# A change to a kernel

A Trainium2 kernel in Tile. Each change is traced through the code before it is run; then its result is given, and at the end why.

## The inputs

From the reference program:

~~~python
kernel_name = 'mk_gps_d1_gnn_r16_3d0857'
~~~

The reference program's inputs, by name, type and shape:

~~~text
x: float32 [3125, 256]
src: int32 [100000]
dst: int32 [100000]
edge_attr_3: float32 [100000, 3]
L0_gnn_W1: float32 [256, 259]
L0_gnn_b1: float32 [256]
L0_gnn_W2: float32 [256, 512]
L0_mix_Wq: float32 [4, 256, 256]
L0_mix_Wk: float32 [4, 256, 256]
L0_mix_Wv: float32 [4, 256, 256]
L0_mix_Wo: float32 [4, 256, 256]
L0_mix_bo: float32 [4, 256]
L0_mix_ln1_g: float32 [4, 256]
L0_mix_ln1_b: float32 [4, 256]
L0_mix_W1: float32 [4, 256, 1024]
L0_mix_b1: float32 [4, 1024]
L0_mix_W2: float32 [4, 1024, 256]
L0_mix_b2: float32 [4, 256]
L0_mix_ln2_g: float32 [4, 256]
L0_mix_ln2_b: float32 [4, 256]
L0_ffn_gate_w: float32 [256, 16]
L0_ffn_gate_b: float32 [16]
L0_ffn_w1: float32 [16, 256, 512]
L0_ffn_b1: float32 [16, 512]
L0_ffn_w2: float32 [16, 512, 256]
L0_ffn_b2: float32 [16, 256]
L0_ffn_gamma: float32 [256]
L0_ffn_beta: float32 [256]
~~~

## The kernel

This version passes the check below. Parts that the changes do not touch are left out, as marked.

~~~python
from contextlib import ExitStack
import concourse.bass as bass
import concourse.tile as tile
from concourse import mybir
from concourse.masks import make_identity
from concourse._compat import with_exitstack
F32 = mybir.dt.float32
I32 = mybir.dt.int32
AF = mybir.ActivationFunctionType
ALU = mybir.AluOpType
AX = mybir.AxisListType
PSUM = bass.MemoryType.PSUM
DRAM = bass.MemoryType.DRAM
N = 3125
D = 256
P = 128
TP = 125
NT = N // TP
KC = D // P
NE = 100000
NCH = (NE + P - 1) // P
G = 4
NTAB = 4
ROWS = 26 * P
DEPTH = 4
HEADS = 8
DH = D // HEADS
FF = 1024
# ... lines 29 to 38 stand in the diff
    return [range(i, min(i + size, n)) for i in range(0, n, size)]
@with_exitstack
def gps_layer(ctx: ExitStack, tc: tile.TileContext, a, out):
    nc = tc.nc
    def cols(t0, n=1):
        return slice(t0 * TP, (t0 + n) * TP)
    consts = ctx.enter_context(tc.tile_pool(name="consts", bufs=1))
    psum = ctx.enter_context(tc.tile_pool(name="psum", bufs=4, space=PSUM))
    ident = consts.tile([P, P], F32, name="ident")
    make_identity(nc, ident)
    xm = consts.tile([TP, NT, D], F32, name="xm")
    mv = consts.tile([TP, NT, 2], F32, name="mv")
    rstd = consts.tile([TP, NT], F32, name="rstd")
    def mm_tile(name):
        return psum.tile([P, 512], F32, tag="mm", name=name)
    def stats(pool, src, t):
        st = pool.tile([TP, 6], F32, tag="bnst", name="bnst", bufs=3)
        nc.vector.bn_stats(st, src)
        nc.vector.bn_aggr(mv[:, t, :], st)
    def finish_stats():
        nc.vector.tensor_scalar(rstd, mv[:, :, 1], EPS, None, op0=ALU.add)
        nc.scalar.activation(rstd, rstd, AF.Sqrt)
        nc.vector.reciprocal(rstd, rstd)
    def normalize(dst, src, t):
        nc.vector.tensor_scalar(dst, src, mv[:, t, 0:1], rstd[:, t:t + 1],
                                op0=ALU.subtract, op1=ALU.mult)
    def transposed(src, n, name):
        ps = mm_tile(name).rearrange("p (c m) -> p c m", c=KC)
        for c in range(KC):
            for i in range(n):
                nc.tensor.transpose(ps[:, c, i * TP:(i + 1) * TP], src[:, i, c * P:(c + 1) * P],
                                    ident[:TP, :TP])
        return ps[:, :, :n * TP]
    with ExitStack() as ph:
        big = ph.enter_context(tc.tile_pool(name="big", bufs=1))
        wts = ph.enter_context(tc.tile_pool(name="wts", bufs=1))
        tmp = ph.enter_context(tc.tile_pool(name="tmp", bufs=2))
        edge = ph.enter_context(tc.tile_pool(name="edge", bufs=2))
        dram = ph.enter_context(tc.tile_pool(name="dram", bufs=1, space=DRAM))
        xnT = big.tile([P, KC, N], F32, name="xnT")
        hT = big.tile([P, KC, N], F32, name="hT")
        kb = big.tile([P, NT * D], F32, name="kb")
        ks = kb[:TP].rearrange("p (t d) -> p t d", d=D)
        gTs = kb.rearrange("p (b f m) -> p b f m", b=2, f=NF)
        lnp = consts.tile([P, DEPTH, 4, KC], F32, name="lnp")
        ffb = consts.tile([P, DEPTH, NF], F32, name="ffb")
        ones = consts.tile([TP, 1], F32, name="ones")
        nc.vector.memset(ones, 1.0)
        bmask = consts.tile([P, P], F32, name="bmask")
        nc.vector.memset(bmask, 0.0)
        for h in range(P // DH):
            nc.vector.memset(bmask[h * DH:(h + 1) * DH, h * DH:(h + 1) * DH], 1.0)
        src_i = edge.tile([P, NCH], I32, name="src_i", bufs=1)
        dst_i = edge.tile([P, NCH], I32, name="dst_i", bufs=1)
        dst_f = edge.tile([P, NCH], F32, name="dst_f", bufs=1)
        spare = edge.tile([P, 1], F32, name="spare", bufs=1)
        before = edge.tile([P, P], F32, name="before", bufs=1)
        zero = edge.tile([P, 512], F32, name="zero", bufs=1)
        w1h = edge.tile([P, KC, D], F32, name="w1h", bufs=1)
        w1w = edge.tile([3, D], F32, name="w1w", bufs=1)
        b1 = edge.tile([TP, D], F32, name="b1", bufs=1)
        proj = dram.tile([N, D], F32, name="proj")
        tabs = [dram.tile([ROWS, D], F32, name=f"tab{i}") for i in range(NTAB)]
        xv = a["x"].rearrange("(t p) d -> p t d", p=TP)
        for r in groups(NT, 5):
            nc.sync.dma_start(xm[:, r[0]:r[-1] + 1, :], xv[:, r[0]:r[-1] + 1, :])
        nc.sync.dma_start(w1h, a["gnn_W1h"].rearrange("(c p) n -> p c n", p=P))
        nc.sync.dma_start(w1w, a["gnn_W1w"])
        nc.sync.dma_start(b1, rows_bcast(a["gnn_b1"], TP))
        last = NE % P
        for dst, main, tail in ((src_i, "src_main", "src_tail"), (dst_i, "dst_main", "dst_tail")):
            nc.sync.dma_start(dst[:, :NCH - 1], a[main])
            nc.sync.dma_start(dst[:last, NCH - 1:], a[tail])
        nc.sync.dma_start(lnp, a["mix_ln"])
        nc.sync.dma_start(ffb, a["mix_b1"])
        nc.vector.memset(zero, 0.0)
        for t in tabs:
            v = t.rearrange("(p r) d -> p (r d)", p=P).rearrange("p (k m) -> p k m", m=512)
            nc.sync.dma_start(v, zero[:, None, :].to_broadcast([P, v.shape[1], 512]))
        wk = wvq = wo = w1 = w2 = None
        def load_attn(l):
            nonlocal wk, wvq
            wk = wts.tile([P, KC, D], F32, name="wk")
            wvq = wts.tile([P, KC, 2 * D], F32, name="wvq")
            nc.sync.dma_start(wk, a["mix_Wk"][l].rearrange("(c p) n -> p c n", p=P))
            nc.sync.dma_start(wvq, a["mix_Wvq"][l].rearrange("(c p) n -> p c n", p=P))
        def load_rest(l):
            nonlocal wo, w1, w2
            wo = wts.tile([P, KC, D], F32, name="wo")
            w1 = wts.tile([P, KC, FF], F32, name="w1")
            w2 = wts.tile([P, NF, D], F32, name="w2")
            nc.sync.dma_start(wo, a["mix_Wo"][l].rearrange("(c p) n -> p c n", p=P))
            nc.sync.dma_start(w1, a["mix_W1"][l].rearrange("(c p) n -> p c n", p=P))
            nc.sync.dma_start(w2, a["mix_W2"][l].rearrange("(c p) n -> p c n", p=P))
        load_attn(0)
        nc.gpsimd.iota(spare, pattern=[[0, 1]], base=N, channel_multiplier=1,
                       allow_small_or_imprecise_dtypes=True)
        nc.vector.memset(before, 1.0)
        nc.gpsimd.affine_select(out=before, in_=before, compare_op=ALU.is_gt, fill=0.0, base=0,
                                pattern=[[-1, P]], channel_multiplier=1)
        nc.vector.tensor_copy(dst_f[:, :NCH - 1], dst_i[:, :NCH - 1])
        nc.vector.tensor_copy(dst_f[:last, NCH - 1:], dst_i[:last, NCH - 1:])
        for t in range(NT):
            stats(tmp, xm[:, t, :], t)
        finish_stats()
        for r in groups(NT, 2):
            t0, n = r[0], len(r)
            for t in r:
                normalize(xm[:, t, :], xm[:, t, :], t)
            ps = transposed(xm[:, t0:t0 + n, :], n, "xnT_ps")
            nc.scalar.copy(xnT[:, :, cols(t0, n)], ps)
            pp = mm_tile("proj_ps")[:TP].rearrange("p (i d) -> p i d", d=D)
            for i, t in enumerate(r):
                for c in range(KC):
                    nc.tensor.matmul(pp[:, i, :], xnT[:, c, cols(t)], w1h[:, c, :],
                                     start=(c == 0), stop=(c == KC - 1))
            pj = tmp.tile([TP, 2, D], F32, tag="xh", name="pj")
            nc.vector.tensor_add(pj[:, :n, :], pp[:, :n, :],
                                 b1[:, None, :].to_broadcast([TP, n, D]))
            nc.sync.dma_start(proj[t0 * TP:(t0 + n) * TP, :].rearrange("(i p) d -> p i d", p=TP),
                              pj[:, :n, :])
            for t in r:
                stats(tmp, xm[:, t, :], t)
        ps_w = ph.enter_context(tc.tile_pool(name="ps_w", bufs=1, space=PSUM))
        ps_s = ph.enter_context(tc.tile_pool(name="ps_s", bufs=2, space=PSUM))
        edge_groups = groups(NCH, G)
        def load_group(r):
            e0, e1 = r[0] * P, min((r[-1] + 1) * P, NE)
            gat = edge.tile([P, G, D], F32, name="gat", bufs=3)
            ea = edge.tile([3, G * P], F32, name="ea")
            drow = edge.tile([P, G * P], I32, name="drow")
            nc.sync.dma_start(ea[:, :e1 - e0], a["eaT"][:, e0:e1])
            nc.sync.dma_start(drow[:, :e1 - e0], rows_bcast(a["dst"][e0:e1], P))
            for j, c in enumerate(r):
                n = min(P, NE - c * P)
                nc.gpsimd.indirect_dma_start(
                    out=gat[:n, j, :], out_offset=None, in_=proj,
                    in_offset=bass.IndirectOffsetOnAxis(ap=src_i[:n, c:c + 1], axis=0))
            return gat, ea, drow
        def edges():
            ahead = load_group(edge_groups[0])
            for g, r in enumerate(edge_groups):
                gat, ea, drow = ahead
                if g + 1 < len(edge_groups):
                    ahead = load_group(edge_groups[g + 1])
                same = edge.tile([P, G, P], F32, name="same")
                scr = edge.tile([P, P], F32, name="scr")
                cnt = edge.tile([P, G], F32, name="cnt")
                idx = edge.tile([P, G], I32, name="idx", bufs=3)
                tgt = edge.tile([P, G], F32, name="tgt")
                sizes = [min(P, NE - c * P) for c in r]
                for j, c in enumerate(r):
                    n = sizes[j]
                    dr = drow[:n, j * P:j * P + n]
                    nc.vector.tensor_scalar(same[:n, j, :n], dr, dst_f[:n, c:c + 1], None,
                                            op0=ALU.is_equal)
                    nc.vector.scalar_tensor_tensor(scr[:n, :n], dr, dst_f[:n, c:c + 1],
                                                   before[:n, :n], op0=ALU.is_equal,
                                                   op1=ALU.mult, accum_out=cnt[:n, j:j + 1])
                runs = [(0, sizes.count(P), P)] + [(j, j + 1, n) for j, n in enumerate(sizes) if n < P]
                for j0, j1, n in runs:
                    if j1 > j0:
                        dc = dst_f[:n, r[0] + j0:r[0] + j1]
                        cn, tg = cnt[:n, j0:j1], tgt[:n, j0:j1]
                        nc.vector.tensor_scalar(tg, dc, -1.0, spare[:n], op0=ALU.mult, op1=ALU.add)
                        nc.vector.scalar_tensor_tensor(tg, cn, 0.0, tg, op0=ALU.is_gt, op1=ALU.mult)
                        nc.vector.tensor_add(idx[:n, j0:j1], tg, dc)
                for j0 in range(0, len(r), 2):
# ... lines 207 to 215 left out
                    osb = edge.tile([P, 2, D], F32, name="osb", bufs=4)
                    for j, w in spans:
# ... lines 218 to 222 left out
                        nc.scalar.activation(msg[:n, o:o + w, :], msg[:n, o:o + w, :], AF.Relu)
# ... lines 224 to 226 left out
                        nc.scalar.copy(osb[:n, o:o + w, :], pq[:n, o:o + w, :])
                        for k in range(w):
                            nc.gpsimd.indirect_dma_start(
                                out=tabs[r[j + k] % NTAB],
                                out_offset=bass.IndirectOffsetOnAxis(ap=idx[:n, j + k:j + k + 1], axis=0),
                                in_=osb[:n, o + k, :], in_offset=None, compute_op=ALU.add)
                yield
        ps_c = ph.enter_context(tc.tile_pool(name="ps_c", bufs=1, space=PSUM))
        scale = float(DH) ** -0.25
        def mixer():
            load_rest(0)
            for l in range(DEPTH):
                finish_stats()
                bo = wts.tile([TP, D], F32, name="bo")
                b2 = wts.tile([TP, D], F32, name="b2")
                nc.sync.dma_start(bo, rows_bcast(a["mix_bo"][l], TP))
                nc.sync.dma_start(b2, rows_bcast(a["mix_b2"][l], TP))
                kmx = tmp.tile([TP, 2, D], F32, name="kmx", bufs=1)
                for r in groups(NT, 2):
                    t0, n = r[0], len(r)
                    xh = tmp.tile([TP, 2, D], F32, tag="xh", name="xh")
                    for i, t in enumerate(r):
                        normalize(xh[:, i, :], xm[:, t, :], t)
                    ps = transposed(xh, n, "hT_ps")
                    affine(hT[:, :, cols(t0, n)], ps, l, 0)
                    kp = mm_tile("k_ps")[:TP].rearrange("p (i d) -> p i d", d=D)
                    for i, t in enumerate(r):
                        for c in range(KC):
                            nc.tensor.matmul(kp[:, i, :], hT[:, c, cols(t)], wk[:, c, :],
                                             start=(c == 0), stop=(c == KC - 1))
                    nc.scalar.copy(ks[:, t0:t0 + n, :], kp[:, :n, :])
                    if t0 == 0:
# ... lines 259 to 264 left out
                kcol = tmp.tile([P, KC], F32, name="kcol", bufs=1)
                nc.vector.tensor_reduce(kcol, ps, axis=AX.X, op=ALU.max)
                ps = mm_tile("kmb_ps")[:TP, :D]
                for c in range(KC):
                    nc.tensor.transpose(ps[:, c * P:(c + 1) * P],
                                        kcol[:, c:c + 1].to_broadcast([P, TP]), ident)
                kmb = tmp.tile([TP, D], F32, name="kmb", bufs=1)
                nc.vector.tensor_copy(kmb, ps)
                cps = ps_c.tile([P, 512], F32, name="cps")
                for r in groups(NT, 2):
                    t0, n = r[0], len(r)
                    kt = ks[:, t0:t0 + n, :]
                    nc.vector.tensor_sub(kt, kt, kmb[:, None, :].to_broadcast([TP, n, D]))
                    nc.scalar.activation(kt, kt, AF.Exp, scale=scale)
                    vs = tmp.tile([TP, 2, D], F32, name="vs")
                    qs = tmp.tile([TP, 2, D], F32, name="qs")
                    qm = tmp.tile([TP, 2, HEADS], F32, name="qm")
                    for i, t in enumerate(r):
                        ps = mm_tile("vq_ps")[:TP]
                        for c in range(KC):
                            nc.tensor.matmul(ps, hT[:, c, cols(t)], wvq[:, c, :],
                                             start=(c == 0), stop=(c == KC - 1))
                        nc.scalar.copy(vs[:, i, :], ps[:, :D])
                        qv = ps[:, D:].rearrange("p (h d) -> p h d", d=DH)
                        nc.vector.tensor_reduce(qm[:, i, :], qv, axis=AX.X, op=ALU.max)
                        nc.vector.tensor_sub(qs[:, i, :].rearrange("p (h d) -> p h d", d=DH), qv,
                                             qm[:, i, :, None].to_broadcast([TP, HEADS, DH]))
                    for i, t in enumerate(r):
                        for c in range(KC):
                            fc = slice(c * P, (c + 1) * P)
                            nc.tensor.matmul(cps[:, fc], vs[:, i, fc], ks[:, t, fc],
                                             start=(t == 0 and c == 0), stop=False)
                            nc.tensor.matmul(cps[:, D + c:D + c + 1], ks[:, t, fc], ones,
                                             start=False, stop=(t == NT - 1 and c == KC - 1))
                    qf = qs[:, :n, :].rearrange("p i (h d) -> p (i h) d", d=DH)
                    nc.scalar.activation(qs[:, :n, :], qs[:, :n, :], AF.Exp, scale=scale)
                    qr = tmp.tile([TP, 2 * HEADS], F32, name="qr")
                    nc.vector.tensor_reduce(qr[:, :n * HEADS], qf, axis=AX.X, op=ALU.add)
                    nc.vector.reciprocal(qr[:, :n * HEADS], qr[:, :n * HEADS])
                    nc.vector.tensor_mul(qf, qf, qr[:, :n * HEADS, None].to_broadcast([TP, n * HEADS, DH]))
                    ps = transposed(qs, n, "qT_ps")
                    nc.scalar.copy(hT[:, :, cols(t0, n)], ps)
                    xs = xm[:, t0:t0 + n, :]
                    nc.vector.tensor_add(xs, xs, bo[:, None, :].to_broadcast([TP, n, D]))
# ... lines 309 to 311 left out
                ctxT = tmp.tile([P, KC, P], F32, name="ctxT", bufs=1)
                ksr = tmp.tile([P, KC], F32, name="ksr", bufs=1)
                nc.vector.tensor_mul(ctxT, cps[:, :D].rearrange("p (c d) -> p c d", c=KC),
                                     bmask[:, None, :].to_broadcast([P, KC, P]))
                nc.vector.reciprocal(ksr, cps[:, D:D + KC])
                mps = mm_tile("m_ps").rearrange("p (c d) -> p c d", c=KC)
                mo = tmp.tile([P, KC, D], F32, name="mo", bufs=1)
                for c in range(KC):
                    nc.tensor.matmul(mps[:, c, :], ctxT[:, c, :], wo[:, c, :], start=True, stop=True)
                    nc.vector.tensor_scalar(mo[:, c, :], mps[:, c, :], ksr[:, c:c + 1], None, op0=ALU.mult)
                for r in groups(NT, 2):
                    t0, n = r[0], len(r)
                    ps = mm_tile("y_ps")[:TP].rearrange("p (i d) -> p i d", d=D)
                    for i, t in enumerate(r):
                        for c in range(KC):
                            nc.tensor.matmul(ps[:, i, :], hT[:, c, cols(t)], mo[:, c, :],
                                             start=(c == 0), stop=(c == KC - 1))
                    xs = xm[:, t0:t0 + n, :]
                    nc.vector.tensor_add(xs, xs, ps[:, :n, :])
                    for t in r:
                        stats(tmp, xm[:, t, :], t)
                    yield
                finish_stats()
                def second(b, r):
                    for q in groups(len(r), 2):
                        n = len(q)
                        ps = mm_tile("f2_ps")[:TP].rearrange("p (i d) -> p i d", d=D)
                        for i, o in enumerate(q):
                            for f in range(NF):
                                nc.tensor.matmul(ps[:, i, :], gTs[:, b % 2, f, o * TP:(o + 1) * TP],
                                                 w2[:, f, :], start=(f == 0), stop=(f == NF - 1))
                        xs = xm[:, r[q[0]]:r[q[-1]] + 1, :]
                        nc.vector.tensor_add(xs, xs, ps[:, :n, :])
                        if l + 1 < DEPTH:
                            for o in q:
                                stats(tmp, xm[:, r[o], :], r[o])
                blocks = groups(NT, FB)
                for b, r in enumerate(blocks):
                    for q in groups(len(r), 2):
                        t0, n = r[q[0]], len(q)
                        xh = tmp.tile([TP, 2, D], F32, tag="xh", name="xh2")
                        for i in range(n):
                            normalize(xh[:, i, :], xm[:, t0 + i, :], t0 + i)
                        ps = transposed(xh, n, "h2T_ps")
                        affine(hT[:, :, cols(t0, n)], ps, l, 2)
                    xs = xm[:, r[0]:r[-1] + 1, :]
                    nc.vector.tensor_add(xs, xs, b2[:, None, :].to_broadcast([TP, len(r), D]))
                    m = len(r) * TP
                    for f in range(NF):
                        ps = mm_tile("f1_ps")[:, :m]
                        for c in range(KC):
                            nc.tensor.matmul(ps, w1[:, c, f * P:(f + 1) * P], hT[:, c, cols(r[0], len(r))],
                                             start=(c == 0), stop=(c == KC - 1))
                        nc.scalar.activation(gTs[:, b % 2, f, :m], ps, AF.Gelu, bias=ffb[:, l, f:f + 1])
                    if b > 0:
                        second(b - 1, blocks[b - 1])
                    yield
                second(len(blocks) - 1, blocks[-1])
                if l + 1 < DEPTH:
                    load_rest(l + 1)
                yield
        def affine(dst, ps, l, which):
            nc.scalar.activation(dst[:, 0, :], ps[:, 0, :], AF.Identity,
                                 scale=lnp[:, l, which, 0:1], bias=lnp[:, l, which + 1, 0:1])
            nc.vector.tensor_scalar(dst[:, 1, :], ps[:, 1, :], lnp[:, l, which, 1:2],
                                    lnp[:, l, which + 1, 1:2], op0=ALU.mult, op1=ALU.add)
        steps_m = DEPTH * (3 * len(groups(NT, 2)) + len(groups(NT, FB)) + 1)
        m, e = mixer(), edges()
        done = 0
        for i in range(steps_m):
            next(m)
            want = (i + 1) * len(edge_groups) // steps_m
            for _ in range(want - done):
                next(e)
            done = want
        for _ in m:
            pass
        for _ in e:
            pass
        w2g = wts.tile([P, 2 * KC, D], F32, tag="wvq", name="w2g")
        nc.sync.dma_start(w2g, a["gnn_W2"].rearrange("(c p) n -> p c n", p=P))
        ss = tmp.tile([TP, NT], F32, name="ss", bufs=1)
        tv = [t[:N, :].rearrange("(t p) d -> p t d", p=TP) for t in tabs]
        size = NTAB * 2 * D
        hTf = hT[:TP].rearrange("p c m -> p (c m)")
        parts = [hTf[:, k * size:(k + 1) * size].rearrange("p (k i d) -> p k i d", k=NTAB, d=D)
                 for k in range(KC * N // size)]
        for g, r in enumerate(groups(NT, 2)):
            t0, n = r[0], len(r)
            part = parts[g % len(parts)]
            for k in range(NTAB):
                nc.sync.dma_start(part[:, k, :n, :], tv[k][:, t0:t0 + n, :])
            half = NTAB // 2
            while half:
                nc.vector.tensor_add(part[:, :half, :n, :], part[:, :half, :n, :],
                                     part[:, half:2 * half, :n, :])
                half //= 2
            hn = tmp.tile([P, KC, 2 * TP], F32, tag="qs", name="hn")
            nc.scalar.copy(hn[:, :, :n * TP], transposed(part[:, 0], n, "hnT_ps"))
            ps = mm_tile("h_ps")[:TP].rearrange("p (i d) -> p i d", d=D)
            for i, t in enumerate(r):
                for c in range(KC):
                    nc.tensor.matmul(ps[:, i, :], xnT[:, c, cols(t)], w2g[:, c, :],
                                     start=(c == 0), stop=False)
                for c in range(KC):
                    nc.tensor.matmul(ps[:, i, :], hn[:, c, i * TP:(i + 1) * TP], w2g[:, KC + c, :],
                                     start=False, stop=(c == KC - 1))
            hl = ks[:, t0:t0 + n, :]
            nc.scalar.activation(hl, ps[:, :n, :], AF.Relu)
            for t in r:
                sq = tmp.tile([TP, D], F32, tag="xh", name="sq")
                nc.vector.scalar_tensor_tensor(sq, ks[:, t, :], 1.0, ks[:, t, :], op0=ALU.mult,
                                               op1=ALU.mult, accum_out=ss[:, t:t + 1])
        nc.scalar.activation(ss, ss, AF.Sqrt)
        nc.vector.tensor_scalar(ss, ss, 1e-12, None, op0=ALU.max)
        nc.vector.reciprocal(ss, ss)
        for r in groups(NT, 2):
            t0, n = r[0], len(r)
            xr = tmp.tile([TP, 2, D], F32, tag="vs", name="xr")
            nc.sync.dma_start(xr[:, :n, :], xv[:, t0:t0 + n, :])
            nc.vector.tensor_add(xr[:, :n, :], xr[:, :n, :], xm[:, t0:t0 + n, :])
            for i, t in enumerate(r):
                nc.vector.scalar_tensor_tensor(xm[:, t, :], ks[:, t, :], ss[:, t:t + 1], xr[:, i, :],
                                               op0=ALU.mult, op1=ALU.add)
# ... lines 436 to 465 stand in the diff
        for g, r in enumerate(groups(NT, 2)):
            t0, n = r[0], len(r)
            for t in r:
                normalize(acc[:, t, :], xm[:, t, :], t)
# ... lines 470 to 570 stand in the diff
    main = (NE // P) * P
    def chunked(v):
        return v[:main].reshape(-1, P).T, v[main:].reshape(-1, 1)
    def per_partition(v):
        w = v.reshape(*v.shape[:-1], -1, P)
        return np.moveaxis(w, -1, 0)
    d = {"x": i["x"], "eaT": i["edge_attr_3"].T, "dst": i["dst"]}
    d["src_main"], d["src_tail"] = chunked(i["src"])
    d["dst_main"], d["dst_tail"] = chunked(i["dst"])
    w1 = i["L0_gnn_W1"]
    d["gnn_W1h"], d["gnn_W1w"] = w1[:, :D].T, w1[:, D:].T
    d["gnn_b1"] = i["L0_gnn_b1"]
    d["gnn_W2"] = i["L0_gnn_W2"].T
    m = {k[7:]: v for k, v in i.items() if k.startswith("L0_mix_")}
    d["mix_ln"] = per_partition(np.stack([m["ln1_g"], m["ln1_b"], m["ln2_g"], m["ln2_b"]], 1))
    d["mix_b1"] = per_partition(m["b1"])
    d["mix_Wk"] = m["Wk"]
    d["mix_Wvq"] = np.concatenate([m["Wv"], m["Wq"]], -1)
# ... lines 589 to 597 stand in the diff
    from concourse.bass_utils import run_bass_kernel_spmd
    nc = bacc.Bacc("TRN2", target_bir_lowering=False, num_devices=1)
    arrays = device_arrays(inputs)
    aps = {k: nc.dram_tensor(k, v.shape, mybir.dt.from_np(v.dtype), kind="ExternalInput").ap()
           for k, v in arrays.items()}
    out = nc.dram_tensor("out", (N, D), F32, kind="ExternalOutput").ap()
    with tile.TileContext(nc) as tc:
        gps_layer(tc, aps, out)
    r = run_bass_kernel_spmd(nc, [arrays], core_ids=[0])
    return r.results[0]["out"]
~~~

## The check

Each version is built for the chip and then run in the instruction-level simulator with its race detector on. The run must end, and the outputs must be finite and agree with the reference within bounds. A version can fail by a data race, a semaphore race, a deadlock, NaN or inf, wrong values, a read of memory that it has not written, or a refusal by the build. The simulator fills memory that was never written with NaN and refuses most reads of bytes that still belong to an earlier tile. Tile gives a tile its slot at its first write; tiles of one tag take their slots in the order in which the code first writes them, while other ready work may be reordered; a deadlock over slots is found when the kernel is built.

## Change 1, to the kernel above

~~~diff
--- before.py
+++ after.py
@@ -29,10 +29,16 @@
 NF = FF // P
 FB = 3
 E = 16
+K = 2
 EF = 512
 NEF = EF // P
+ST = 2 * P
+CAPT = (N + ST - 1) // ST
+CAP = CAPT * ST
+NST = (K * N + E * (ST - 1)) // ST
+GB = 5
+EW = KC * EF + NEF * D + NEF + D
 EPS = 1e-5
-BIG = 3.0e38
 def rows_bcast(ap, parts):
     return bass.AP(tensor=ap.tensor, offset=ap.offset, ap=[[0, parts], [1, ap.shape[-1]]])
 def groups(n, size):
@@ -436,30 +442,30 @@
                 stats(tmp, xm[:, t, :], t)
     with ExitStack() as ph:
         big = ph.enter_context(tc.tile_pool(name="big2", bufs=1))
-        wts = ph.enter_context(tc.tile_pool(name="wts2", bufs=2))
+        wts = ph.enter_context(tc.tile_pool(name="wts2", bufs=3))
         tmp = ph.enter_context(tc.tile_pool(name="tmp2", bufs=2))
+        dram = ph.enter_context(tc.tile_pool(name="dram2", bufs=1, space=DRAM))
         ps_f = ph.enter_context(tc.tile_pool(name="ps_f", bufs=4, space=PSUM))
-        yT = big.tile([P, KC, N], F32, name="yT")
         acc = big.tile([TP, NT, D], F32, name="acc")
         gw = big.tile([P, KC, E], F32, name="gw")
         gb = big.tile([TP, E], F32, name="gb")
-        eb1 = big.tile([P, E, NEF], F32, name="eb1")
-        eb2 = big.tile([E, D], F32, name="eb2")
         gamma = big.tile([TP, D], F32, name="gamma")
         beta = big.tile([TP, D], F32, name="beta")
         nc.sync.dma_start(gw, a["ffn_gate_w"].rearrange("(c p) n -> p c n", p=P))
         nc.sync.dma_start(gb, rows_bcast(a["ffn_gate_b"], TP))
-        nc.sync.dma_start(eb1, a["ffn_b1"])
-        nc.sync.dma_start(eb2, a["ffn_b2"])
         nc.sync.dma_start(gamma, rows_bcast(a["ffn_gamma"], TP))
         nc.sync.dma_start(beta, rows_bcast(a["ffn_beta"], TP))
-        def load_expert(e):
-            ew1 = wts.tile([P, KC, EF], F32, name="ew1")
-            ew2 = wts.tile([P, NEF, D], F32, name="ew2")
-            nc.sync.dma_start(ew1, a["ffn_w1"][e].rearrange("(c p) n -> p c n", p=P))
-            nc.sync.dma_start(ew2, a["ffn_w2"][e].rearrange("(c p) n -> p c n", p=P))
-            return ew1, ew2
-        weights = {0: load_expert(0)}
+        nodes = dram.tile([E * CAP, D], F32, name="nodes")
+        outs = dram.tile([NST * ST, D], F32, name="outs")
+        eid = big.tile([TP, E], F32, name="eid")
+        nc.gpsimd.iota(eid, pattern=[[1, E]], base=0, channel_multiplier=0,
+                       allow_small_or_imprecise_dtypes=True)
+        earlier = big.tile([TP, TP], F32, name="earlier")
+        nc.vector.memset(earlier, 1.0)
+        nc.gpsimd.affine_select(out=earlier, in_=earlier, compare_op=ALU.is_gt, fill=0.0, base=0,
+                                pattern=[[1, TP]], channel_multiplier=-1)
+        every = big.tile([TP, TP], F32, name="every")
+        nc.vector.memset(every, 1.0)
         lps = ps_f.tile([P, 512], F32, tag="fm", name="l_ps")[:TP, :NT * E].rearrange(
             "p (t e) -> p t e", e=E)
         finish_stats()
@@ -470,101 +476,176 @@
             xs = xm[:, t0:t0 + n, :]
             nc.gpsimd.tensor_add(xs, xs, beta[:, None, :].to_broadcast([TP, n, D]))
             ps = transposed(acc[:, t0:t0 + n, :], n, "yT_ps")
+            yT = tmp.tile([P, KC, 2 * TP], F32, name="yT")
             if g % 2:
-                nc.vector.tensor_copy(yT[:, :, cols(t0, n)], ps)
+                nc.vector.tensor_copy(yT[:, :, :n * TP], ps)
             else:
-                nc.scalar.copy(yT[:, :, cols(t0, n)], ps)
-            for t in r:
+                nc.scalar.copy(yT[:, :, :n * TP], ps)
+            for i, t in enumerate(r):
                 for c in range(KC):
-                    nc.tensor.matmul(lps[:, t, :], yT[:, c, cols(t)], gw[:, c, :],
+                    nc.tensor.matmul(lps[:, t, :], yT[:, c, i * TP:(i + 1) * TP], gw[:, c, :],
                                      start=(c == 0), stop=(c == KC - 1))
         lg = big.tile([TP, NT, E], F32, name="lg")
-        gate = big.tile([TP, NT, E], F32, name="gate")
-        hot = [big.tile([TP, NT, E], F32, name=f"hot{i}") for i in range(2)]
-        top = [big.tile([TP, NT], F32, name=f"top{i}") for i in range(2)]
-        first = big.tile([TP, NT], F32, name="first")
-        eid = big.tile([TP, E], F32, name="eid")
-        nc.gpsimd.iota(eid, pattern=[[1, E]], base=-E, channel_multiplier=0,
+        top = big.tile([TP, NT, 8], F32, name="top")
+        which = big.tile([TP, NT, 8], mybir.dt.uint32, name="which")
+        whichf = big.tile([TP, NT, K], F32, name="whichf")
+        hot = big.tile([TP, NT * K, E], F32, name="hot")
+        sel = big.tile([TP, NT, E], F32, name="sel")
+        run = big.tile([TP, NT + 1, E], F32, name="run")
+        pos = big.tile([TP, NT, E], F32, name="pos")
+        gate = big.tile([TP, NT, K], F32, name="gate")
+        gsum = big.tile([TP, NT], F32, name="gsum")
+        at_f = big.tile([TP, NT * K], F32, name="at_f")
+        at = big.tile([TP, NT * K], I32, name="at")
+        nc.vector.tensor_scalar(run[:, 0, :], eid, float(CAP), None, op0=ALU.mult)
+        for r in groups(NT, GB):
+            t0, n = r[0], len(r)
+            tt, kk = slice(t0, t0 + n), slice(t0 * K, (t0 + n) * K)
+            nc.vector.tensor_add(lg[:, tt, :], lps[:, tt, :], gb[:, None, :].to_broadcast([TP, n, E]))
+            for t in r:
+                nc.vector.max(top[:, t, :], lg[:, t, :])
+                nc.vector.max_index(which[:, t, :], top[:, t, :], lg[:, t, :])
+            nc.vector.tensor_copy(whichf[:, tt, :], which[:, tt, :K])
+            wf = whichf[:, tt, :].rearrange("p t k -> p (t k)")
+            nc.vector.tensor_tensor(hot[:, kk, :], eid[:, None, :].to_broadcast([TP, n * K, E]),
+                                    wf[:, :, None].to_broadcast([TP, n * K, E]), op=ALU.is_equal)
+            hk = hot[:, kk, :].rearrange("p (t k) e -> p t k e", k=K)
+            nc.vector.tensor_add(sel[:, tt, :], hk[:, :, 0, :], hk[:, :, 1, :])
+            ps = mm_tile("rank_ps")[:TP, :2 * GB * E].rearrange("p (b t e) -> p b t e", b=2, e=E)
+            nc.tensor.matmul(ps[:, 0, :n, :], earlier, sel[:, tt, :], start=True, stop=True)
+            nc.tensor.matmul(ps[:, 1, :n, :], every, sel[:, tt, :], start=True, stop=True)
+            for i, t in enumerate(r):
+                nc.vector.tensor_add(run[:, t + 1, :], run[:, t, :], ps[:, 1, i, :])
+            nc.vector.tensor_add(pos[:, tt, :], run[:, tt, :], ps[:, 0, :n, :])
+            mine = tmp.tile([TP, GB, K, E], F32, name="mine")
+            nc.vector.tensor_mul(mine[:, :n], hk, pos[:, tt, None, :].to_broadcast([TP, n, K, E]))
+            nc.vector.tensor_reduce(at_f[:, kk], mine[:, :n].rearrange("p t k e -> p (t k) e"),
+                                    axis=AX.X, op=ALU.add)
+            nc.vector.tensor_copy(at[:, kk], at_f[:, kk])
+            for t in r:
+                for k in range(K):
+                    i = nc.gpsimd.indirect_dma_start(
+                        out=nodes, out_offset=bass.IndirectOffsetOnAxis(
+                            ap=at[:, t * K + k:t * K + k + 1], axis=0),
+                        in_=acc[:, t, :], in_offset=None)
+                    tc.declare_no_dep(i.ins, group="dispatch", reason="every slot has one node")
+                    tc.add_to_no_dep_group("dispatch", i.ins)
+            nc.vector.tensor_sub(gate[:, tt, 1], top[:, tt, 1], top[:, tt, 0])
+            nc.scalar.activation(gate[:, tt, 1], gate[:, tt, 1], AF.Exp)
+            nc.vector.tensor_scalar(gsum[:, tt], gate[:, tt, 1], 1.0, None, op0=ALU.add)
+            nc.vector.reciprocal(gate[:, tt, 0], gsum[:, tt])
+            nc.vector.tensor_mul(gate[:, tt, 1], gate[:, tt, 1], gate[:, tt, 0])
+        cnt = big.tile([TP, E], F32, name="cnt")
+        cnt_i = big.tile([TP, E], I32, name="cnt_i")
+        upto = big.tile([TP, E], F32, name="upto")
+        one = big.tile([TP, E], F32, name="one")
+        shift = big.tile([TP, E], F32, name="shift")
+        nc.vector.memset(one, 1.0)
+        nc.vector.tensor_sub(cnt, run[:, NT, :], run[:, 0, :])
+        nc.vector.tensor_scalar(cnt_i, cnt, float(ST - 1), None, op0=ALU.add)
+        nc.vector.tensor_scalar(cnt_i, cnt_i, ST.bit_length() - 1, None, op0=ALU.logical_shift_right)
+        nc.vector.tensor_copy(cnt, cnt_i)
+        nc.vector.tensor_tensor_scan(upto, one, cnt, 0.0, op0=ALU.mult, op1=ALU.add)
+        nc.vector.tensor_sub(shift, upto, cnt)
+        nc.vector.scalar_tensor_tensor(shift, shift, float(ST), run[:, 0, :], op0=ALU.mult,
+                                       op1=ALU.subtract)
+        tid = big.tile([1, NST], F32, name="tid")
+        done = big.tile([1, NST, E], F32, name="done")
+        tile_e = big.tile([1, NST], F32, name="tile_e")
+        tile_r = big.tile([1, NST], F32, name="tile_r")
+        tile_i = big.tile([1, 2, NST], I32, name="tile_i")
+        nc.gpsimd.iota(tid, pattern=[[1, NST]], base=0, channel_multiplier=0,
                        allow_small_or_imprecise_dtypes=True)
-        eid_b = eid[:, None, :].to_broadcast([TP, NT, E])
-        def per_node(v):
-            return v[:, :, None].to_broadcast([TP, NT, E])
-        nc.vector.tensor_add(lg, lps, gb[:, None, :].to_broadcast([TP, NT, E]))
-        for i in range(2):
-            nc.vector.tensor_reduce(top[i], lg, axis=AX.X, op=ALU.max)
-            nc.vector.tensor_tensor(hot[i], lg, per_node(top[i]), op=ALU.is_equal)
-            nc.vector.tensor_mul(hot[i], hot[i], eid_b)
-            nc.vector.tensor_reduce(first, hot[i], axis=AX.X, op=ALU.min)
-            nc.vector.tensor_tensor(hot[i], eid_b, per_node(first), op=ALU.is_equal)
-            if i == 0:
-                nc.vector.scalar_tensor_tensor(lg, hot[0], -BIG, lg, op0=ALU.mult, op1=ALU.add)
-        nc.vector.tensor_sub(top[1], top[1], top[0])
-        nc.scalar.activation(top[1], top[1], AF.Exp)
-        nc.vector.tensor_scalar(top[0], top[1], 1.0, None, op0=ALU.add)
-        nc.vector.reciprocal(top[0], top[0])
-        nc.vector.tensor_mul(top[1], top[1], top[0])
-        for i in range(2):
-            nc.vector.tensor_mul(hot[i], hot[i], per_node(top[i]))
-        nc.vector.tensor_add(gate, hot[0], hot[1])
-        gateT = big.tile([E, N], F32, name="gateT")
-        for r in groups(NT, 4):
-            n = len(r)
-            ps = ps_f.tile([P, 512], F32, tag="fm", name="gT_ps")[:E]
-            for i, t in enumerate(r):
-                nc.tensor.transpose(ps[:, i * TP:(i + 1) * TP], gate[:, t, :], ident[:TP, :TP])
-            nc.scalar.copy(gateT[:, cols(r[0], n)], ps[:, :n * TP])
-        for r in groups(NT, 2):
+        nc.vector.tensor_tensor(done, upto[:1, None, :].to_broadcast([1, NST, E]),
+                                tid[:, :, None].to_broadcast([1, NST, E]), op=ALU.is_le)
+        nc.vector.tensor_reduce(tile_e, done, axis=AX.X, op=ALU.add)
+        nc.vector.tensor_scalar(tile_e, tile_e, float(E - 1), None, op0=ALU.min)
+        nc.vector.tensor_mul(done, done, cnt[:1, None, :].to_broadcast([1, NST, E]))
+        nc.vector.tensor_reduce(tile_r, done, axis=AX.X, op=ALU.add)
+        nc.vector.tensor_sub(tile_r, tid, tile_r)
+        nc.vector.tensor_scalar(tile_r, tile_r, float(CAPT - 1), float(ST), op0=ALU.min, op1=ALU.mult)
+        nc.vector.scalar_tensor_tensor(tile_r, tile_e, float(CAP), tile_r, op0=ALU.mult, op1=ALU.add)
+        nc.vector.tensor_copy(tile_i[:, 0, :], tile_e)
+        nc.vector.tensor_copy(tile_i[:, 1, :], tile_r)
+        mine = big.tile([TP, NT * K, E], F32, name="mine2")
+        back_f = big.tile([TP, NT * K], F32, name="back_f")
+        back = big.tile([TP, NT * K], I32, name="back")
+        nc.vector.tensor_mul(mine, hot, shift[:, None, :].to_broadcast([TP, NT * K, E]))
+        nc.vector.tensor_reduce(back_f, mine, axis=AX.X, op=ALU.add)
+        nc.vector.tensor_add(back, back_f, at_f)
+        SP = [mybir.EngineType.SP]
+        which_e, first = [], []
+        def load_tile(i):
+            if i % 8 == 0:
+                ii = slice(i, min(i + 8, NST))
+                which_e.extend(nc.values_load_multi_w_load_instructions(
+                    tile_i[:, 0, ii], engines=SP, min_val=0, max_val=E - 1,
+                    skip_runtime_bounds_check_because="cut off above at E - 1")[1])
+                first.extend(nc.values_load_multi_w_load_instructions(
+                    tile_i[:, 1, ii], engines=SP, min_val=0, max_val=E * CAP - ST,
+                    skip_runtime_bounds_check_because="its parts are cut off above")[1])
+            ew = wts.tile([P, EW], F32, name="ew")
+            yg = wts.tile([P, 2, D], F32, name="yg")
+            nc.sync.dma_start(yg, nodes[bass.ds(first[i], ST), :].rearrange("(i p) d -> p i d", p=P))
+            nc.sync.dma_start(ew, a["ffn_w"][bass.ds(which_e[i], 1), :, :].rearrange(
+                "o p n -> p (o n)"))
+            return ew, yg
+        ahead = [load_tile(0), load_tile(1)]
+        for i in range(NST):
+            ew, yg = ahead.pop(0)
+            if i + 2 < NST:
+                ahead.append(load_tile(i + 2))
+            ew1 = ew[:, :KC * EF].rearrange("p (c n) -> p c n", c=KC)
+            ew2 = ew[:, KC * EF:KC * EF + NEF * D].rearrange("p (f n) -> p f n", f=NEF)
+            eb1 = ew[:, EW - D - NEF:EW - D]
+            eb2 = ew[:, EW - D:]
+            ps = mm_tile("ygT_ps").rearrange("p (c m) -> p c m", c=KC)
+            for c in range(KC):
+                for h in range(2):
+                    nc.tensor.transpose(ps[:, c, h * P:(h + 1) * P], yg[:, h, c * P:(c + 1) * P], ident)
+            ygT = tmp.tile([P, KC, ST], F32, name="ygT")
+            nc.scalar.copy(ygT, ps)
+            hs = tmp.tile([P, NEF, ST], F32, name="hs")
+            for f0 in range(0, NEF, 2):
+                ps = ps_f.tile([P, 512], F32, tag="fm", name="e1_ps").rearrange("p (f m) -> p f m", f=2)
+                for f in (f0, f0 + 1):
+                    for c in range(KC):
+                        nc.tensor.matmul(ps[:, f - f0, :], ew1[:, c, f * P:(f + 1) * P], ygT[:, c, :],
+                                         start=(c == 0), stop=(c == KC - 1))
+                nc.vector.tensor_scalar(hs[:, f0, :], ps[:, 0, :], eb1[:, f0:f0 + 1], 0.0,
+                                        op0=ALU.add, op1=ALU.max)
+                nc.scalar.activation(hs[:, f0 + 1, :], ps[:, 1, :], AF.Relu,
+                                     bias=eb1[:, f0 + 1:f0 + 2])
+            ps = mm_tile("e2_ps").rearrange("p (h d) -> p h d", d=D)
+            for h in range(2):
+                for f in range(NEF):
+                    nc.tensor.matmul(ps[:, h, :], hs[:, f, h * P:(h + 1) * P], ew2[:, f, :],
+                                     start=(f == 0), stop=(f == NEF - 1))
+            o = tmp.tile([P, 2, D], F32, name="o", bufs=3)
+            nc.vector.tensor_add(o, ps, eb2[:, None, :].to_broadcast([P, 2, D]))
+            nc.scalar.dma_start(outs[i * ST:(i + 1) * ST, :].rearrange("(i p) d -> p i d", p=P), o)
+        for t in range(NT):
+            for k in range(K):
+                og = tmp.tile([TP, D], F32, name="og", bufs=6)
+                nc.gpsimd.indirect_dma_start(
+                    out=og, out_offset=None, in_=outs,
+                    in_offset=bass.IndirectOffsetOnAxis(ap=back[:, t * K + k:t * K + k + 1], axis=0))
+                nc.vector.scalar_tensor_tensor(acc[:, t, :], og, gate[:, t, k:k + 1], acc[:, t, :],
+                                               op0=ALU.mult, op1=ALU.add)
+            stats(tmp, acc[:, t, :], t)
+        ov = out.rearrange("(t p) d -> p t d", p=TP)
+        for r in groups(NT, 5):
             t0, n = r[0], len(r)
-            ps = mm_tile("gb_ps")[:TP].rearrange("p (i d) -> p i d", d=D)
-            for i, t in enumerate(r):
-                nc.tensor.matmul(ps[:, i, :], gateT[:, cols(t)], eb2, start=True, stop=True)
-            nc.vector.tensor_add(acc[:, t0:t0 + n, :], acc[:, t0:t0 + n, :], ps[:, :n, :])
-        def second(e, r, hs):
-            ew2 = weights[e][1]
-            for q in groups(len(r), 2):
-                ps = mm_tile("e2_ps")[:TP].rearrange("p (i d) -> p i d", d=D)
-                for i, o in enumerate(q):
-                    for f in range(NEF):
-                        nc.tensor.matmul(ps[:, i, :], hs[:, f, o * TP:(o + 1) * TP], ew2[:, f, :],
-                                         start=(f == 0), stop=(f == NEF - 1))
-                for i, o in enumerate(q):
-                    t = r[o]
-                    nc.vector.scalar_tensor_tensor(acc[:, t, :], ps[:, i, :], gate[:, t, e:e + 1],
-                                                   acc[:, t, :], op0=ALU.mult, op1=ALU.add)
-                    if e == E - 1:
-                        stats(tmp, acc[:, t, :], t)
-        pending = None
-        for e in range(E):
-            ew1 = weights[e][0]
-            if e + 1 < E:
-                weights[e + 1] = load_expert(e + 1)
-            for r in groups(NT, 4):
-                m = len(r) * TP
-                hs = tmp.tile([P, NEF, 4 * TP], F32, name="hs")
-                for f in range(NEF):
-                    ps = ps_f.tile([P, 512], F32, tag="fm", name="e1_ps")[:, :m]
-                    for c in range(KC):
-                        nc.tensor.matmul(ps, ew1[:, c, f * P:(f + 1) * P], yT[:, c, cols(r[0], len(r))],
-                                         start=(c == 0), stop=(c == KC - 1))
-                    bias = eb1[:, e, f:f + 1]
-                    if f % 4 == 3:
-                        nc.vector.tensor_scalar(hs[:, f, :m], ps, bias, 0.0, op0=ALU.add, op1=ALU.max)
-                    else:
-                        nc.scalar.activation(hs[:, f, :m], ps, AF.Relu, bias=bias)
-                if pending:
-                    second(*pending)
-                pending = (e, r, hs)
-        second(*pending)
-        finish_stats()
-        ov = out.rearrange("(t p) d -> p t d", p=TP)
-        for r in groups(NT, 2):
-            t0, n = r[0], len(r)
+            tt = slice(t0, t0 + n)
+            nc.vector.tensor_scalar(rstd[:, tt], mv[:, tt, 1], EPS, None, op0=ALU.add)
+            nc.scalar.activation(rstd[:, tt], rstd[:, tt], AF.Sqrt)
+            nc.vector.reciprocal(rstd[:, tt], rstd[:, tt])
             for t in r:
                 normalize(acc[:, t, :], acc[:, t, :], t)
-            ys = acc[:, t0:t0 + n, :]
+            ys = acc[:, tt, :]
             nc.vector.tensor_mul(ys, ys, gamma[:, None, :].to_broadcast([TP, n, D]))
-            nc.gpsimd.tensor_add(ys, ys, xm[:, t0:t0 + n, :])
-            nc.sync.dma_start(ov[:, t0:t0 + n, :], ys)
+            nc.gpsimd.tensor_add(ys, ys, xm[:, tt, :])
+            nc.sync.dma_start(ov[:, tt, :], ys)
 def device_arrays(inputs):
     import numpy as np
     i = {k: np.asarray(v) for k, v in inputs.items()}
@@ -589,9 +670,13 @@
     for k in ("Wo", "bo", "W1", "W2", "b2"):
         d["mix_" + k] = m[k]
     f = {k[7:]: v for k, v in i.items() if k.startswith("L0_ffn_")}
-    for k in ("gate_w", "gate_b", "w1", "w2", "b2", "gamma", "beta"):
+    for k in ("gate_w", "gate_b", "gamma", "beta"):
         d["ffn_" + k] = f[k]
-    d["ffn_b1"] = per_partition(f["b1"])
+    def by_partition(w):
+        return np.moveaxis(w.reshape(E, -1, P, w.shape[-1]), 2, 1).reshape(E, P, -1)
+    d["ffn_w"] = np.concatenate([by_partition(f["w1"]), by_partition(f["w2"]),
+                                 np.moveaxis(f["b1"].reshape(E, NEF, P), 2, 1),
+                                 np.broadcast_to(f["b2"][:, None, :], (E, P, D))], -1)
     return {k: np.ascontiguousarray(v) for k, v in d.items()}
 def kernel(**inputs):
     import concourse.bacc as bacc
~~~

### Trace

1. The hunks, in order.
- Constants: `K=2`, `ST=256`, `CAPT=13`, `CAP=3328`, `NST=(6250+4080)//256=40`, `GB=5`, `EW=1024+1024+4+256=2308`; `BIG` goes.
- Pools: `wts2` gets 3 slots. `yT`, `eb1`, `eb2` and `load_expert` go. New DRAM tiles are `nodes` [53248, 256] and `outs` [10240, 256]; `eid`, `earlier` and `every` are added.
- Main hunk: `yT` becomes a `tmp2` tile per group. It adds top-2 routing by `max`/`max_index`, rank matmuls on tag `mm`, scatters into `nodes` in group "dispatch", tile tables `tile_i`, register-addressed loads of `yg` and `ew`, the expert matmuls, stores to `outs`, gathers through `back`, and the tail in groups of 5.
- Host: `ffn_w` packs w1, w2, b1 and b2 per partition.

2. Is `yT` consistent? Each group writes `yT[:, :, :n * TP]` and reads `i * TP:(i + 1) * TP` for i < n. The last group has n=1 and reads columns 0..124, which it wrote. `lps` takes 25×16=400 columns of one bank. Each t opens with `start=(c == 0)` after the previous t has closed, so only bits are cleared and finished data stays.

3. Are the slots unique?
- `earlier` keeps 1 where j − p > 0, so `ps[:, 0]` at partition m counts the selections of partitions below m. `ps[:, 1]` counts the whole tile.
- `run[:, 0, :]` is e×3328, and `run[:, t + 1, :]` adds the tile's count. `pos` = `run[t]` + rank within the tile.
- A node whose two choices differ gets one slot per expert. An expert holds at most 3125 < 3328 rows, and the largest index is below 53248, exact in fp32.
- The two matmuls write columns 0..79 and 80..159 of one bank, both with `start=True, stop=True`, and nothing accumulates.
- With unique slots the "dispatch" exemption joins DMAs that write disjoint rows. How `declare_no_dep` treats the first scatter, or later readers of `nodes`, is not printed. The group holds only the scatters.

4. Who writes `nodes`? The only writer is the scatter `out=nodes ... in_=acc[:, t, :]`, 25×2 DMAs of 125 rows, 6250 rows of 53248. For expert e these are rows e×3328 up to e×3328+count_e−1. The first phase clears its scatter targets with `nc.sync.dma_start(v, zero[:, None, :]...)` over `tabs`. No such line is added for `nodes`, which is a fresh tile of the new pool `dram2`.

5. Tile tables. `cnt` becomes ceil(count/256) through +255 and a shift by 8, and `upto` is its running sum. With an even load of about 390 nodes per expert, `cnt`=2 and `upto`=2,4,…,32.
- i=0: `tile_e`=0, `tile_r`=0, rows 0..255.
- i=1: `done` is all 0 because 2 ≤ 1 is false, so `tile_r`=256 and rows 256..511 are read.
- i=17: `tile_e`=8, 17−16=1, start 8×3328+256=26880.
- i=39: all 16 are done, `tile_e`=min(16,15)=15, `tile_r`=min(39−32,12)×256=1792, start 51712, end 51967.
The largest possible start is 15×3328+3072=52992=`E * CAP - ST`, so every read lies inside the tensor.

6. Does every load of `yg` read written rows? `nc.sync.dma_start(yg, nodes[bass.ds(first[i], ST), :]...)` always takes 256 rows. In the example, tile 1 reads rows 256..511 while rows 390..511 have no writer. This holds for any routing: the counts sum to 6250, which is 24×256+106, so at least one expert has a last tile that is partly unwritten. Surplus tiles, where i is at or past `upto[15]`, read rows from the start of expert 15 again: at i=32, `tile_r`=32−32=0, which is written. By i=34 the start is 512 rows in, past that expert's count. Across the run 40×256=10240 rows are read against 6250 written. Reading unwritten DRAM is certain on every schedule.

7. What does the simulator hold there? Never-written memory is NaN. Whether the bytes of `nodes` overlap the released `proj`/`tabs`, and would then hold an earlier tile's data, is not printed. `nodes` is 54.5 MB and those five tiles total about 16.8 MB, so most of it is untouched memory at any placement. The first short tile normally belongs to expert 0, at the low rows of `nodes`, where reuse of `proj` is conceivable. The placement is not printed.

8. Following the NaN. If the load passes, `yg` has NaN rows, and `nc.tensor.transpose(ps[:, c, h * P:(h + 1) * P], yg[:, h, ...], ident)` takes a 128-row block that mixes written and NaN rows. The Trainium skill, "TensorE: Matmul & The Clock Gate", describes the transpose as a matmul of the data against the identity in a transpose mode.
- If it moves data only, NaN fills the columns of `ygT` for the padding rows. It then reaches `hs` and those partitions of `o`, and rows of `outs` that `back` never names.
- If it is computed as a product, NaN×0 spoils all 128 columns of the block and real nodes get NaN in `out`.
In both readings, if the load passes, NaN enters SBUF and PSUM from the first short tile on. Whether it is flagged there or only in the output is the open point.

9. The way back. `shift` = (`upto` − `cnt`)×256 − e×3328, so `back` = first tile of e ×256 + rank. For e=8 and rank 300 that is 16×256+300=4396, in tile 17, row 44, which was loaded from 26880+44=8×3328+300. The sum of `cnt` is at most 40, so `back` < 10240. All 40 stores fill `outs` entirely. The `(i p)` layout matches on load and store.

10. Slots. `ew` and `yg` have 3 slots each. `load_tile(i + 2)` is issued while i and i+1 are live, which makes exactly 3. At i=1 tile 3 takes the slot of tile 0, whose readers are all traced in trip 0, so no cycle forms. PSUM use is `mm` 4 banks plus `fm` 4 banks, 8 in all, as before.

11. Legality and the remaining lines.
- Each DVE instruction has at most one PSUM input, and the GpSimd operations touch SBUF only.
- The shift acts on int32 in and out with the amount 8. Whether the builder accepts that, `max` on 16 columns, or the register loads (16 per 8 tiles) is not decided by a printed line.
- `hs[:, f0]` on DVE and `hs[:, f0 + 1]` on ScalarE read one bank of one tile, and Tile serializes such a pair.
- The offsets in `ew` are 0, 1024, 2048 (b1) and 2052 (b2), the same as the host's concatenation order.
- The gates are 1/(1+exp(d)) and exp(d)/(1+exp(d)), as in the removed block, and b2 is now gated through `o`.
- The tail writes `rstd[:, tt]` before `normalize` reads it.

12. Forecast. The routing arithmetic, slots and banks close. The one certain fault is the load of `yg` from rows of `nodes` that no instruction writes (steps 4 and 6). It is expected to fail first either as a refused read of unwritten or stale memory or as NaN passing through the transposes and matmuls. Since never-written memory is filled with NaN, NaN on the way is ranked first and the refused read second. A race report on the "dispatch" scatters or a build refusal is possible but not shown. A pass remains possible if the NaN stays in rows that `back` never gathers and is not flagged.

Verdict before the run: it produces NaN or inf (chance of passing: 27 in 100).

### Result

The version produced NaN or inf.

~~~text
NonfiniteError: nodes_20566 has 41216 nan elements, 62.890625%
~~~

## Trying a fix

Steps 4 and 6 found this fault: of the 256×256 window that a `yg` load takes from `nodes`, 41216 elements, or 161 whole rows (62.890625%), are NaN. Since window positions follow the routing, every row of `nodes` needs a finite value before the scatters.

~~~diff
--- before.py
+++ after.py
@@ -458,4 +458,10 @@
         nodes = dram.tile([E * CAP, D], F32, name="nodes")
         outs = dram.tile([NST * ST, D], F32, name="outs")
+        blank = big.tile([P, 512], F32, name="blank")
+        nc.vector.memset(blank, 0.0)
+        for e in range(E):
+            v = nodes[e * CAP:(e + 1) * CAP, :].rearrange("(p r) d -> p (r d)", p=P).rearrange(
+                "p (k m) -> p k m", m=512)
+            nc.sync.dma_start(v, blank[:, None, :].to_broadcast([P, v.shape[1], 512]))
         eid = big.tile([TP, E], F32, name="eid")
         nc.gpsimd.iota(eid, pattern=[[1, E]], base=0, channel_multiplier=0,
~~~

Sixteen DMAs, each of the 3328×256 shape already used for `tabs`, cover all 53248 rows, so padding and surplus tiles read zeros or node rows. `blank` adds 2 KiB per partition. The scatters must follow the fills; the fills stand outside group "dispatch", so that order should be kept. If the exemption drops it for later scatters, a race would show. A fault in the untested expert or gather code is the other risk. Chance of passing: 77 in 100.

The patched version passed the check.

The run confirms that the filled `nodes` clears the NaN check without a race report; the patched version was not run on a chip. The fills cure the read. The scatters now wait for fills of all 53248 rows; opening `dram2` and filling in the first phase, as for `tabs`, would be another place. "every row of `nodes` needs a finite value before the scatters" is too strong: the loads read at most 10240 different rows, and a row without a node needs its value only before its load.

## Why change 1 failed

A load of fixed size needs a writer for every row it takes, whether or not a later gather uses the result. This follows from the check's rule that never-written memory holds NaN, and the message objects to NaN already in `nodes`. Before the change each expert ran over all nodes, and its matmuls read only the columns of `yT` that the copies of the transposed nodes had filled.

On a chip (not run), both expert matmuls keep padding rows apart and `back` never gathers them. Whether a stale NaN spreads through a TensorE transpose is open, so harm is unsettled.

The trace in hindsight. Steps 4 and 6 decided it, by the right cause.

Step 8 left the place of the report open, and step 12 ranked first a place that is too late: "NaN passing through the transposes and matmuls". The message names `nodes`, likely at the load.

Step 11, "GpSimd operations touch SBUF only", is false: its indirect DMAs address `nodes` and `outs` in DRAM. None touches PSUM. Step 1 lists `eid` among the additions, but `eid` was there before: the change moves it and sets its base from `-E` to 0.

Step 7 guessed at placement and at expert 0. The window held NaN, and the message names no expert.

The surplus tiles of step 6 are a second case, which the fills of the patched version cover as well. That version keeps the shift, `max`, the register loads and the "dispatch" group, so the build and the simulator accept them.

To carry over. When a change scatters a data-dependent number of rows into a fresh DRAM tile and reads it back in fixed-size windows, find the writer of the rows after each region's last entry. Do the same for the rows that surplus windows read.
